# A change to a kernel

A Trainium2 kernel in raw Bass. Each change is traced through the code before it is run; then its result is given, and at the end why.

## The inputs

From the reference program:

~~~python
kernel_name = 'mk_conv_preact_d2_conv_nchw8_r2_1a1ac5'
~~~

The reference program's inputs, by name, type and shape:

~~~text
x: float32 [2, 8, 256, 512]
L0_conv_Wq: float32 [8, 256, 256]
L0_conv_bq: float32 [8, 256]
L0_conv_q_conv_w: float32 [8, 8, 1, 7]
L0_conv_q_conv_b: float32 [8]
L0_conv_Wk: float32 [8, 256, 256]
L0_conv_bk: float32 [8, 256]
L0_conv_k_conv_w: float32 [8, 8, 1, 7]
L0_conv_k_conv_b: float32 [8]
L0_conv_Wv: float32 [8, 256, 256]
L0_conv_bv: float32 [8, 256]
L0_conv_v_conv_w: float32 [8, 8, 1, 7]
L0_conv_v_conv_b: float32 [8]
L0_conv_Wo: float32 [8, 256, 256]
L0_conv_bo: float32 [8, 256]
L0_conv_o_conv_w: float32 [8, 8, 1, 1]
L0_conv_o_conv_b: float32 [8]
L1_conv_weight: float32 [8, 8, 3, 3]
L1_conv_bias: float32 [8]
~~~

## The kernel

This version passes the check below. Parts that the changes do not touch are left out, as marked.

~~~python
import math
from contextlib import ExitStack
import numpy as np
import concourse.bass as bass
from concourse import mybir
FP32 = mybir.dt.float32
BF16 = mybir.dt.bfloat16
ALU = mybir.AluOpType
ACT = mybir.ActivationFunctionType
AX = mybir.AxisListType
B, C, F, W = 2, 8, 256, 512
P = 128
HEADS = 8
DH = F // HEADS
GROUPS = 4
CPG = C // GROUPS
FH = F // P
QKV = 3 * F
TAPS = 7
PAD = TAPS // 2
# ... lines 21 to 27 stand in the diff
OR = KR - 3
BLOCKS = -(-F // OR)
def sphere_taps():
    polar = np.linspace(1.0 / (2 * F), 1.0 - 1.0 / (2 * F), F) * np.pi
    sin_p, cos_p = np.sin(polar), np.cos(polar)
    scale = np.pi / F
    taps = [dict() for _ in range(F)]
    for ky in range(3):
        for kx in range(3):
            dx, dy = (kx - 1) * scale, (ky - 1) * scale
            radial, height = sin_p + cos_p * dy, -cos_p + sin_p * dy
            shift = np.arctan2(dx, radial) / (2 * np.pi) * W
            row = np.arctan2(np.sqrt(radial ** 2 + dx ** 2), -height) / np.pi * F - 0.5
            for h in range(F):
                y0, x0 = int(np.floor(row[h])), int(np.floor(shift[h]))
                wy, wx = row[h] - y0, shift[h] - x0
                for yy, cy in ((y0, 1 - wy), (y0 + 1, wy)):
                    for xx, cx in ((x0, 1 - wx), (x0 + 1, wx)):
                        at = taps[h].setdefault((min(max(yy, 0), F - 1), xx), {})
                        at[(ky, kx)] = at.get((ky, kx), 0.0) + cy * cx
    return taps
def sphere_plan():
    taps = sphere_taps()
    blocks, entries = [], []
    for i in range(BLOCKS):
        h0, n = OR * i, min(OR, F - OR * i)
        used = [(h, at, k) for h in range(h0, h0 + n) for at, k in taps[h].items()]
        r0 = min(min(at[0] for _, at, _ in used), F - KR)
        assert max(at[0] for _, at, _ in used) < r0 + KR
        shifts = sorted({at[1] for _, at, _ in used})
        blocks.append((h0, n, r0, shifts, len(entries)))
        for s in shifts:
            coef = np.zeros((3, 3, KR, OR))
# ... lines 61 to 64 left out
            entries.append(coef)
    e = np.stack(entries, 3)
    side = e[[0, 2]].reshape(2 * 3 * KR, -1)
    centre = e[1].reshape(3 * KR, -1)
    return blocks, np.concatenate([side, np.zeros((P - 6 * KR, side.shape[1]))]).astype(np.float32), \
        np.concatenate([centre, np.zeros((P - 3 * KR, side.shape[1]))]).astype(np.float32)
SPHERE_BLOCKS, SPHERE_SIDE, SPHERE_CENTRE = sphere_plan()
ENTRIES = SPHERE_SIDE.shape[1] // OR
CHUNK = 36
CHUNKS = -(-ENTRIES // CHUNK)
SPHERE_SIDE, SPHERE_CENTRE = (np.pad(a, ((0, 0), (0, (CHUNKS * CHUNK - ENTRIES) * OR))) for a in (SPHERE_SIDE, SPHERE_CENTRE))
def sphere_runs():
    runs = []
    for i, (h0, n, r0, shifts, _) in enumerate(SPHERE_BLOCKS):
        j = runs[-1][0] if runs else None
        if runs and (n, h0 - r0, shifts) == (SPHERE_BLOCKS[j][1], SPHERE_BLOCKS[j][0] - SPHERE_BLOCKS[j][2], SPHERE_BLOCKS[j][3]):
            runs[-1] = (j, runs[-1][1] + 1)
        else:
            runs.append((i, 1))
    return runs
SPHERE_RUNS = sphere_runs()
MAX_SHIFT = max(max(abs(s) for s in blk[3]) for blk in SPHERE_BLOCKS)
PAD_L = max(-min(min(blk[3]) for blk in SPHERE_BLOCKS), 0)
PAD_R = max(max(blk[3]) for blk in SPHERE_BLOCKS)
# ... lines 89 to 100 stand in the diff
    part = np.arange(P)
    same_group = (part[:, None] % C // CPG == part[None, :] % C // CPG) / float(P // C * CPG)
    slot = np.zeros((P, KR), np.float32)
    slot[part, part % KR] = 1.0
    return {
        "ident": np.eye(P, dtype=np.float32),
        "cos": cos, "sin": sin,
        "same_group": same_group.astype(np.float32),
        "slot": slot,
        "side": SPHERE_SIDE, "centre": SPHERE_CENTRE,
    }
def allocators(nc, ctx):
    def sb(name, shape, dt=FP32):
        return ctx.enter_context(nc.sbuf_tensor(name, shape, dt))
    def ps(name, shape):
        return ctx.enter_context(nc.psum_tensor(name, shape, FP32))
    def sem(name):
        return ctx.enter_context(nc.semaphore(name))
    return sb, ps, sem
def used(n):
    return not isinstance(n, int) or n > 0
def primed(engine, sems, n):
    for s in sems:
        engine.sem_inc(s, n)
def project(nc, T, Y):
    with ExitStack() as ctx:
        sb, ps, sem = allocators(nc, ctx)
# ... lines 128 to 142 left out
        zero = sb("p_zero", [2 * PAD * C, QKV])
        w = [sb(f"p_w{s}", [P, FH, QKV]) for s in range(2)]
        wh = [sb(f"p_wh{s}", [P, FH, QKV], BF16) for s in range(2)]
        wl = [sb(f"p_wl{s}", [P, FH, QKV], BF16) for s in range(2)]
        bias = [sb(f"p_bias{s}", [P, 2, QKV // 2]) for s in range(2)]
        WT = W // P
        y = [sb(f"p_y{s}", [P, 2, QKV // 2]) for s in range(WT)]
        acc = [ps(f"p_acc{s}", [P, 2, 512]) for s in range(WT)]
# ... lines 151 to 166 left out
        acc_full = [sem(f"p_acc_full{s}") for s in range(2)]
# ... lines 168 to 172 left out
        def _(sp):
            primed(sp, y_out, 1)
            for k, (b, g) in enumerate(ORDER):
                t0 = (b * C + g * CPG) * FH
                sp.dma_start(x[:, t0:t0 + GT, :],
                             T["x"][b, g * CPG:(g + 1) * CPG].rearrange("c (f p) w -> p (c f) w", p=P)).then_inc(x_in[k], 16)
            sp.wait_ge(zero_set, 1)
            for b in range(B):
                sp.dma_start(Y[b, 0:PAD].rearrange("w c f -> (w c) f"), zero[0:PAD * C]).then_inc(zero_out, 16)
                for r0 in range(PAD + W, YROWS, 2 * PAD):
                    n = min(2 * PAD, YROWS - r0)
                    sp.dma_start(Y[b, r0:r0 + n].rearrange("w c f -> (w c) f"), zero[0:n * C]).then_inc(zero_out, 16)
# ... lines 185 to 195 left out
        def _(act):
            for cc in range(2):
                act.dma_start(w[cc][:], T["w_qkv"][cc].rearrange("(h p) n -> p h n", p=P)).then_inc(w_in[cc], 16)
                act.dma_start(bias[cc][:], T["b_qkv"][cc:cc + 1].rearrange("a (h n) -> a h n", h=2)
                              .broadcast_to([P, 2, QKV // 2])).then_inc(bias_in[cc], 16)
            act.wait_ge(dve, 3)
            nc.scalar.activation(std[:], vare[:], ACT.Sqrt).then_inc(std_ready, 1)
            for k, (b, g) in enumerate(ORDER):
                t0 = (b * C + g * CPG) * FH
                act.wait_ge(normed, k + 1)
                nc.scalar.activation(xh[:, t0:t0 + GT, :], x[:, t0:t0 + GT, :], ACT.Copy).then_inc(x_hi, 1)
            def high_part(i, cc):
                act.wait_ge(w_in[cc], 16 * (i + 1))
                act.wait_ge(acc_full[cc], 1 + i * B * WT)
                nc.scalar.activation(wh[cc][:], w[cc][:], ACT.Copy).then_inc(wh_done, 1)
            for cc in range(2):
                high_part(0, cc)
            with act.Fori(1, C // 2) as i:
                for cc in range(2):
                    act.wait_ge(w_split, 2 * i + cc - 1)
                    act.dma_start(w[cc][:], T["w_qkv"][bass.ds(2 * i + cc, 1)].rearrange("a (h p) n -> p (a h) n", p=P)).then_inc(w_in[cc], 16)
                    act.wait_ge(y_ready[WT - 1], 1 + B * (2 * i + cc - 1))
                    act.dma_start(bias[cc][:], T["b_qkv"][bass.ds(2 * i + cc, 1)].rearrange("a (h n) -> a h n", h=2)
                                  .broadcast_to([P, 2, QKV // 2])).then_inc(bias_in[cc], 16)
                    high_part(i, cc)
        @block.gpsimd
        def _(pool):
            nc.gpsimd.memset(ones[:], 1.0 / P).then_inc(ones_set, 1)
            nc.gpsimd.memset(zero[:], 0.0).then_inc(zero_set, 1)
            with pool.Fori(0, C // 2) as i:
                for cc in range(2):
                    pool.wait_ge(wh_done, 2 * i + cc + 1)
                    nc.gpsimd.tensor_tensor(wl[cc][:], w[cc][:], wh[cc][:], ALU.subtract).then_inc(w_split, 1)
        @block.vector
        def _(v):
# ... lines 231 to 241 left out
            nc.vector.tensor_tensor(dev[:], mv[:, :, 0], acc[WT - 1][:, 0, 0:B * GROUPS], ALU.subtract).then_inc(group_stats, 1)
            v.wait_ge(group_stats, B * GROUPS + 1)
            nc.vector.tensor_tensor(dev2[:], dev[:], dev[:], ALU.mult).then_inc(group_stats, 1)
# ... lines 245 to 247 left out
            nc.vector.tensor_scalar(vare[:], var[:], 1e-5, None, ALU.add).then_inc(dve, 1)
# ... lines 249 to 251 left out
            nc.vector.scalar_tensor_tensor(shift[:], mean[:], -1.0, rstd[:], ALU.mult, ALU.mult).then_inc(dve, 1)
            v.wait_ge(dve, 5)
            for k, (b, g) in enumerate(ORDER):
                t0, kg = (b * C + g * CPG) * FH, b * GROUPS + g
                nc.vector.tensor_scalar(x[:, t0:t0 + GT, :], x[:, t0:t0 + GT, :], rstd[:, kg:kg + 1], shift[:, kg:kg + 1],
                                        ALU.mult, ALU.add).then_inc(normed, 1)
            for k, (b, g) in enumerate(ORDER):
                t0 = (b * C + g * CPG) * FH
                v.wait_ge(x_hi, k + 1)
                nc.vector.tensor_tensor(xl[:, t0:t0 + GT, :], x[:, t0:t0 + GT, :], xh[:, t0:t0 + GT, :], ALU.subtract).then_inc(x_lo, 1)
            with v.Fori(0, C // 2) as i:
                for cc in range(2):
                    v.wait_ge(bias_in[cc], 16 * (i + 1))
                    for b in range(B):
                        for t in range(WT):
                            n = (i * 2 + cc) * B + b
                            v.wait_ge(acc_full[cc], 1 + (i * B + b) * WT + t + 1)
                            v.wait_ge(y_out[t], 1 + 16 * n)
                            nc.vector.tensor_tensor(y[t][:], acc[t][:, :, 0:QKV // 2], bias[cc][:], ALU.add).then_inc(y_ready[t], 1)
        @block.tensor
        def _(pe):
            primed(pe, acc_full, 1)
# ... lines 274 to 279 left out
            with pe.Fori(0, C // 2) as i:
                for cc in range(2):
                    pe.wait_ge(w_split, 2 * i + cc + 1)
                    for b in range(B):
                        pe.wait_ge(x_lo, i * 2 + b + 1)
                        for t in range(WT):
                            n = (i * 2 + cc) * B + b
                            pe.wait_ge(y_ready[t], 1 + n)
                            for half in range(2):
                                cols = slice(half * (QKV // 2), (half + 1) * (QKV // 2))
                                for fh in range(FH):
                                    tile = bass.ds(i * (2 * FH) + (b * C + cc) * FH + fh, 1)
                                    hi = xh[:, tile, t * P:(t + 1) * P].rearrange("p a n -> p (a n)")
                                    lo = xl[:, tile, t * P:(t + 1) * P].rearrange("p a n -> p (a n)")
                                    out = acc[t][:, half, 0:QKV // 2]
                                    nc.tensor.matmul(out, hi, wh[cc][:, fh, cols], start=fh == 0, stop=False)
                                    nc.tensor.matmul(out, hi, wl[cc][:, fh, cols], start=False, stop=False)
                                    last = nc.tensor.matmul(out, lo, wh[cc][:, fh, cols], start=False, stop=fh == FH - 1)
                            last.then_inc(acc_full[cc], 1)
def convolve(nc, T, Y, QK, V):
# ... lines 300 to 325 stand in the diff
        rope_done = sem("c_rope_done")
        hi_done = sem("c_hi_done")
# ... lines 328 to 439 stand in the diff
        QT = W // P
        STEPS = HEADS * QT
        CHANNELS = 2
        UNITS = B * CHANNELS
        ITERATIONS = C // CHANNELS
        DV = DH + 1
        KROWS = 3 * DH
        SHIFTED = KROWS + 2
        PROBS = 2
        PARTS = 4
        ident = sb("a_ident", [P, P])
        ident16 = sb("a_ident16", [P, P], BF16)
        o = [sb(f"a_o{s}", [P, QT, F]) for s in range(2)]
        q = [sb(f"a_q{u}", [SHIFTED, HEADS, W], BF16) for u in range(UNITS)]
        k = [sb(f"a_k{u}", [SHIFTED, HEADS, W], BF16) for u in range(UNITS)]
        v = [sb(f"a_v{s}", [P, QT, F]) for s in range(2)]
        vp = [sb(f"a_vp{s}", [P, QT * HEADS, DV + DH], BF16) for s in range(2)]
        wo = [sb(f"a_wo{s}", [P, FH, F]) for s in range(CHANNELS)]
# ... lines 458 to 467 left out
        row = [ps(f"a_row{s}", [P, W]) for s in range(2)]
        col = [ps(f"a_col{s}", [P, W]) for s in range(2)]
        mix = [ps(f"a_mix{s}", [P, QT, DV]) for s in range(2)]
        turned = ps("a_turned", [2 * HEADS, W])
        out = ps("a_out", [P, W])
# ... lines 473 to 508 left out
        def pipeline(engine, ops):
# ... lines 510 to 513 left out
            with engine.Fori(0, ITERATIONS - 1) as i:
# ... lines 515 to 520 left out
                for f in at[t]:
                    f(ITERATIONS - 1)
        def steps(first, emit, kinds=range(QT)):
            return [(STEPS * u + first + t, lambda i, u=u, t=t: emit(i, u, t // QT, t % QT))
                    for u in range(UNITS) for t in range(STEPS) if t % QT in kinds]
        def heads(first, emit):
            return [(STEPS * u + first + QT * h, lambda i, u=u, h=h: emit(i, u, h)) for u in range(UNITS) for h in range(HEADS)]
        def units(first, emit):
            return [(STEPS * u + first, lambda i, u=u: emit(i, u)) for u in range(UNITS)]
        def tails(first, emit, kinds=range(2 * FH)):
            return [(STEPS * u + first + 2 * j, lambda i, u=u, j=j: emit(i, u, j)) for u in range(UNITS) for j in kinds]
        block = ctx.enter_context(nc.Block())
        @block.sync
        def _(sp):
            sp.dma_start(ident[:], T["ident"]).then_inc(const_in, 16)
            def load(i):
                for u in range(UNITS):
# ... lines 538 to 544 stand in the diff
                    if used(unit - 1):
                        sp.wait_ge(v_lo, unit - 1)
                    sp.dma_start(v[u % 2][:], V[s, bass.ds(c, 1), 0:W].rearrange("a (t p) f -> p (a t) f", p=P)).then_inc(v_in[u % 2], 16)
                    if s == B - 1:
                        if used(unit - UNITS + 1):
                            sp.wait_ge(out_kept, 2 * FH * (unit - UNITS + 1))
                        sp.dma_start(wo[u // B][:], T["w_o"][bass.ds(c, 1)].rearrange("a (h p) f -> p (a h) f", p=P)).then_inc(wo_in[u // B], 16)
                        sp.dma_start(bo[u // B][:], T["b_o"][bass.ds(c, 1)].rearrange("a p h -> p (a h)")).then_inc(wo_in[u // B], 16)
            load(0)
            with sp.Fori(1, ITERATIONS) as i:
                load(i)
        @block.tensor
        def _(pe):
            pe.wait_ge(const_in, 16)
            pe.wait_ge(ident16_set, 1)
            pe.wait_ge(ones_set, UNITS)
            def row_scores(i, u, h, qt):
# ... lines 562 to 568 left out
            def turn_max(i, u):
# ... lines 570 to 573 left out
                for qt in range(QT):
                    last = nc.tensor.matmul(turned[:, qt * P:(qt + 1) * P], maxparts[u][:, :, qt], ident16[:], start=True, stop=True)
# ... lines 576 to 584 left out
            def mix_step(i, u, h, qt):
# ... lines 586 to 594 left out
                for kt in range(QT):
                    vpart = vp[u % 2][:, kt * HEADS + h, :]
                    nc.tensor.matmul(mix[h % 2][:, qt, :], ph[h % PARTS][:, kt, at], vpart[:, 0:DV], start=kt == 0, stop=False)
                    nc.tensor.matmul(mix[h % 2][:, qt, 0:DH], ph[h % PARTS][:, kt, at], vpart[:, DV:], start=False, stop=False)
# ... lines 599 to 621 left out
        def _(ve):
# ... lines 623 to 626 left out
            for s in range(2):
                nc.vector.memset(vp[s][:, :, DH:DV], 1.0).then_inc(ones_set, 1)
# ... lines 629 to 632 left out
            def split_max(i, u):
                unit = UNITS * i + u
                high, low = (maxparts[u][:, n * HEADS:(n + 1) * HEADS, :].rearrange("p h t -> p (h t)") for n in range(2))
                ve.wait_ge(max_done, STEPS * (unit + 1))
                nc.vector.tensor_copy(high, negmax[u][:]).then_inc(max_hi, 1)
                ve.wait_ge(max_hi, unit + 1)
                nc.vector.tensor_tensor(low, negmax[u][:], high, ALU.subtract).then_inc(max_split, 1)
# ... lines 640 to 643 left out
            def low_part(i, u, h, kt):
                head = HEADS * (UNITS * i + u) + h
                ve.wait_ge(hi_act, HI_ACT * head + kt + 1)
                nc.vector.tensor_tensor(pl[h % PARTS][:, kt, :], prob[h % PROBS][:, kt, :], ph[h % PARTS][:, kt, :],
                                        ALU.subtract).then_inc(lo_dve, 1)
            def invert(i, u, h):
                ve.wait_ge(mixed, QT * (HEADS * (UNITS * i + u) + h + 1))
                nc.vector.reciprocal(inverse[h % 2][:].unsqueeze(2), mix[h % 2][:, :, DH:DV]).then_inc(inverted, 1)
            def norm(i, u, h):
# ... lines 653 to 656 left out
                nc.vector.tensor_tensor(o[u % 2][:, :, h * DH:(h + 1) * DH], mix[h % 2][:, :, 0:DH],
                                        inverse[h % 2][:].unsqueeze(2).broadcast_to([P, QT, DH]), ALU.mult).then_inc(normed, 1)
# ... lines 659 to 661 left out
        def _(act):
            act.wait_ge(ones_set, UNITS + 2)
            def v_high(i, u):
# ... lines 665 to 668 left out
                nc.scalar.activation(vp[u % 2][:, :, 0:DH], v[u % 2][:].rearrange("p t (h d) -> p (t h) d", d=DH), ACT.Copy).then_inc(v_hi, 1)
            def keep_max(i, u):
                unit = UNITS * i + u
                act.wait_ge(max_turned, unit + 1)
                nc.scalar.activation(maxrows[u][:], turned[:], ACT.Copy).then_inc(max_kept, 1)
# ... lines 674 to 686 left out
            def high_part(i, u, h, kt):
                head = HEADS * (UNITS * i + u) + h
                act.wait_ge(exp_done, QT * head + kt + 1)
                nc.scalar.activation(ph[h % PARTS][:, kt, :], prob[h % PROBS][:, kt, :], ACT.Copy).then_inc(hi_act, 1)
            def keep_out(i, u, j):
                unit = UNITS * i + u
                act.wait_ge(out_full, 2 * FH * unit + j + 1)
                if j < FH:
                    nc.scalar.activation(oT[:, j, :], out[:], ACT.Copy).then_inc(out_kept, 1)
                else:
                    if used(unit):
                        act.wait_ge(z_stored[j - FH], 16 * unit)
                    nc.scalar.activation(z[j - FH][:], out[:], ACT.Identity, bias=bo[u // B][:, j - FH:j - FH + 1]).then_inc(out_kept, 1)
# ... lines 700 to 710 left out
        def _(pool):
            def v_low(i, u):
                pool.wait_ge(v_hi, UNITS * i + u + 1)
                nc.gpsimd.tensor_tensor(vp[u % 2][:, :, DV:], v[u % 2][:].rearrange("p t (h d) -> p (t h) d", d=DH),
                                        vp[u % 2][:, :, 0:DH], ALU.subtract).then_inc(v_lo, 1)
            def low_part(i, u, h, kt):
# ... lines 717 to 721 left out
                nc.gpsimd.tensor_tensor(pl[h % PARTS][:, kt, :], prob[h % PROBS][:, kt, :], ph[h % PARTS][:, kt, :],
                                        ALU.subtract).then_inc(lo_pool, 1)
            pipeline(pool, units(EXP - 1, v_low) + steps(EXP + 2, low_part, kinds=(1, 2, 3)))
def residual(nc, T, Z, X1, S):
    with ExitStack() as ctx:
        sb, ps, sem = allocators(nc, ctx)
        NB = F // KR
        U = 4
# ... lines 730 to 741 left out
        consts_in = sem("r_consts_in")
# ... lines 743 to 745 left out
        acc_full = sem("r_acc_full")
# ... lines 747 to 757 left out
        def before(b, i, s):
            return b * NB + i * U + s
        @block.sync
        def _(sp):
            sp.wait_ge(wzero, 1)
            for r in range(KR):
                sp.dma_start(wmix[r * C:(r + 1) * C, r * C:(r + 1) * C], T["w_mix"]).then_inc(consts_in, 16)
                sp.dma_start(bmix[r * C:(r + 1) * C], T["b_mix"]).then_inc(consts_in, 16)
            sp.dma_start(group[:], T["same_group"]).then_inc(consts_in, 16)
            for b in range(B):
                with sp.Fori(0, NB // U) as i:
                    for s in range(U):
                        rows = bass.ds((i * U + s) * KR, KR)
                        sp.wait_ge(acc_full, U + before(b, i, s) - U + 1)
                        sp.dma_start(z[s][:], Z[b, rows].rearrange("h c w -> (h c) w")).then_inc(z_in[s], 16)
                        sp.wait_ge(x1_ready, U + before(b, i, s) - U + 1)
                        sp.dma_start(x[s][:],
                                     T["x"][b, :, rows].rearrange("c h w -> h c w")).then_inc(x_in[s], 16)
# ... lines 776 to 779 left out
        def _(pe):
            primed(pe, [acc_full], U)
            pe.wait_ge(consts_in, 16 * NCONST)
            for b in range(B):
                with pe.Fori(0, NB // U) as i:
                    for s in range(U):
                        pe.wait_ge(z_in[s], 16 * (b * (NB // U) + i + 1))
                        pe.wait_ge(x1_ready, U + before(b, i, s) - U + 1)
                        nc.tensor.matmul(acc[s][:], wmix[:], z[s][:], start=True, stop=True).then_inc(acc_full, 1)
# ... lines 789 to 794 left out
        def _(v):
            primed(v, [x1_ready], U)
            v.wait_ge(consts_in, 16 * NCONST)
            for b in range(B):
                with v.Fori(0, NB // U) as i:
                    for s in range(U):
                        turn = b * (NB // U) + i
                        v.wait_ge(acc_full, U + before(b, i, s) + 1)
                        v.wait_ge(x_in[s], 16 * (turn + 1))
                        v.wait_ge(x1_stored[s], U + 16 * STORES * turn)
                        nc.vector.scalar_tensor_tensor(x1[s][:], acc[s][:], bmix[:], x[s][:], ALU.add, ALU.add).then_inc(x1_ready, 1)
                        v.wait_ge(x1_ready, U + before(b, i, s) + 1)
                        nc.vector.bn_stats(stats[:, b, bass.ds(i * U + s, 1), :].rearrange("p a n -> p (a n)"), x1[s][:]).then_inc(stats_done, 1)
# ... lines 808 to 812 left out
            nc.vector.tensor_tensor(small[:, 1, :], mv[:, :, 0], sums[:, 0, :], ALU.subtract).then_inc(dve, 1)
            v.wait_ge(dve, 2)
            nc.vector.tensor_tensor(small[:, 2, :], small[:, 1, :], small[:, 1, :], ALU.mult).then_inc(dve, 1)
            v.wait_ge(summed, 2)
            nc.vector.tensor_scalar(small[:, 4, :], sums[:, 1, :], 1e-5, None, ALU.add).then_inc(dve, 1)
# ... lines 818 to 820 left out
            nc.vector.scalar_tensor_tensor(out[:, :, 1], small[:, 0, :], -1.0, out[:, :, 0], ALU.mult, ALU.mult).then_inc(dve, 1)
        @block.scalar
        def _(act):
            primed(act, x1_stored, U)
            for b in range(B):
                with act.Fori(0, NB // U) as i:
                    for s in range(U):
                        rows = bass.ds((i * U + s) * KR, KR)
                        act.wait_ge(x1_ready, U + before(b, i, s) + 1)
# ... lines 830 to 839 left out
def sphere(nc, T, X1, S, out):
    with ExitStack() as ctx:
        sb, ps, sem = allocators(nc, ctx)
        M = OR * C
# ... lines 844 to 852 left out
        bias = sb("s_bias", [M, 1])
# ... lines 854 to 862 left out
        consts_in = sem("s_consts_in")
# ... lines 864 to 872 left out
        acc_full = [sem(f"s_acc_full{s}") for s in range(B)]
# ... lines 874 to 892 left out
        def _(sp):
            sp.dma_start(side[:], T["side"]).then_inc(consts_in, 16)
            sp.dma_start(centre[:], T["centre"]).then_inc(consts_in, 16)
            sp.dma_start(slot[:], T["slot"]).then_inc(consts_in, 16)
            for kx in range(3):
                for ky in range(3):
                    to = w_centre if kx == 1 else w_side
                    p0 = (ky if kx == 1 else kx // 2 * 3 + ky) * KR
                    sp.dma_start(to[p0:p0 + KR], T["w_sphere"][kx, ky:ky + 1].broadcast_to([KR, C, C])).then_inc(consts_in, 16)
            for r in range(OR):
                sp.dma_start(bias[r * C:(r + 1) * C], T["b_sphere"]).then_inc(consts_in, 16)
            sp.dma_start(norm[:], S).then_inc(consts_in, 16)
# ... lines 905 to 923 left out
        def _(act):
            act.wait_ge(consts_in, 16 * NCONST)
            with act.Fori(0, CHUNKS) as i:
                for o in range(C):
                    act.wait_ge(made_full, i * C + o + 1)
                    nc.scalar.activation(mat_h[:, bass.ds(i * CHUNK, CHUNK), o::C].rearrange("p e h -> p (e h)"),
                                         made[o % 4][:], ACT.Copy).then_inc(mat_hi, 1)
            for at, h0, n, r0, shifts, e0 in blocks(act):
                c0, cols = span(shifts)
                for b in range(B):
                    act.wait_ge(raw_in[b], 16 * (at + 1))
                    act.wait_ge(xl_done[b], at)
                    nc.scalar.activation(xn[b][:, 0:cols], raw[b][:, 0:cols], ACT.Identity, bias=norm[:, b, 1:2],
                                         scale=norm[:, b, 0:1]).then_inc(xn_done[b], 1)
                    act.wait_ge(xn_done[b], at + 1)
                    act.wait_ge(acc_full[b], at)
                    nc.scalar.activation(xh[b][:, 0:cols], xn[b][:, 0:cols], ACT.Copy).then_inc(xh_done[b], 1)
        @block.vector
        def _(v):
            primed(v, [mat_lo], MADE)
            v.wait_ge(consts_in, 16 * NCONST)
            for o in range(C):
                for k, w_, l_ in ((KS, w_side, l_side), (KC, w_centre, l_centre)):
                    nc.vector.tensor_tensor(l_[0:k, o, :].rearrange("p (s c) -> p s c", c=C),
                                            w_[0:k, o, :].unsqueeze(1).broadcast_to([k, KR, C]),
                                            slot[0:k].unsqueeze(2).broadcast_to([k, KR, C]), ALU.mult).then_inc(l_ready, 1)
            with v.Fori(0, CHUNKS) as i:
                for o in range(C):
                    v.wait_ge(mat_hi, i * C + o + 1)
                    at = bass.ds(i * CHUNK, CHUNK)
                    nc.vector.tensor_tensor(mat_l[:, at, o::C].rearrange("p e h -> p (e h)"), made[o % 4][:],
                                            mat_h[:, at, o::C].rearrange("p e h -> p (e h)"), ALU.subtract).then_inc(mat_lo, 1)
            for at, h0, n, r0, shifts, e0 in blocks(v):
                c0, cols = span(shifts)
                for b in range(B):
                    v.wait_ge(xh_done[b], at + 1)
                    nc.vector.tensor_tensor(xl[b][:, 0:cols], xn[b][:, 0:cols], xh[b][:, 0:cols], ALU.subtract).then_inc(xl_done[b], 1)
                for b in range(B):
                    v.wait_ge(acc_full[b], at + 1)
                    v.wait_ge(res_in[b], 16 * (at + 1))
                    v.wait_ge(y_stored[b], 16 * at)
                    nc.vector.scalar_tensor_tensor(y[b][0:n * C], acc[b][0:n * C, :], bias[0:n * C], res[b][0:n * C],
                                                   ALU.add, ALU.add).then_inc(y_ready[b], 1)
        @block.tensor
        def _(pe):
            pe.wait_ge(l_ready, 2 * C)
            with pe.Fori(0, CHUNKS) as i:
                for o in range(C):
                    pe.wait_ge(mat_lo, MADE + i * C + o - MADE + 1)
                    cols = bass.ds(i * (CHUNK * OR), CHUNK * OR)
                    nc.tensor.matmul(made[o % 4][:], l_side[0:KS, o, :], side[0:KS, cols], start=True, stop=False)
                    nc.tensor.matmul(made[o % 4][:], l_centre[0:KC, o, :], centre[0:KC, cols],
                                     start=False, stop=True).then_inc(made_full, 1)
            pe.wait_ge(mat_lo, MADE + CHUNKS * C)
            for at, h0, n, r0, shifts, e0 in blocks(pe):
                for b in range(B):
                    pe.wait_ge(xl_done[b], at + 1)
                    pe.wait_ge(y_ready[b], at)
                    for j, s in enumerate(shifts):
                        c0 = s - min(shifts)
                        hi = mat_h[:, bass.ds(e0 + j, 1), :].rearrange("p a m -> p (a m)")
                        lo = mat_l[:, bass.ds(e0 + j, 1), :].rearrange("p a m -> p (a m)")
                        nc.tensor.matmul(acc[b][0:M, :], hi, xh[b][:, c0:c0 + W], start=j == 0, stop=False)
                        nc.tensor.matmul(acc[b][0:M, :], hi, xl[b][:, c0:c0 + W], start=False, stop=False)
                        last = nc.tensor.matmul(acc[b][0:M, :], lo, xh[b][:, c0:c0 + W], start=False, stop=j == len(shifts) - 1)
                    last.then_inc(acc_full[b], 1)
def program(nc, T, out):
# ... lines 991 to 997 stand in the diff
    S = dram("S", (P, B, 2))
    project(nc, T, Y)
    convolve(nc, T, Y, QK, V)
    attend(nc, T, QK, V, Z)
    residual(nc, T, Z, X1, S)
    sphere(nc, T, X1, S, out)
def kernel(**inputs):
    import concourse.bacc as bacc
    from concourse.bass_utils import run_bass_kernel_spmd as run
    a = {name: np.asarray(v) for name, v in inputs.items()}
    layer = lambda name: a["L0_conv_" + name]
    taps = np.stack([layer(n + "_conv_w")[:, :, 0, :] for n in "qkv"])
    taps = np.ascontiguousarray(taps.transpose(2, 0, 1, 3)[..., ::-1]).reshape(C, 3 * C, TAPS)
    arrays = {
        "x": a["x"],
        "w_qkv": np.concatenate([layer("W" + n).transpose(0, 2, 1) for n in "qkv"], 2),
        "b_qkv": np.concatenate([layer("b" + n) for n in "qkv"], 1),
        "taps": np.pad(taps, ((0, 0), (0, 0), (KW - TAPS, OW - 1))),
        "qkv_conv_b": np.stack([layer(n + "_conv_b") for n in "qkv"]),
        "w_o": layer("Wo").transpose(0, 2, 1),
        "b_o": layer("bo").reshape(C, FH, P).transpose(0, 2, 1),
        "w_mix": layer("o_conv_w")[:, :, 0, 0].T,
        "b_mix": layer("o_conv_b").reshape(C, 1),
        "w_sphere": a["L1_conv_weight"].transpose(3, 2, 0, 1),
        "b_sphere": a["L1_conv_bias"].reshape(C, 1),
# ... lines 1023 to 1025 left out
    T, ins = {}, {}
    for name, v in arrays.items():
        v = np.ascontiguousarray(v)
        ins["in_" + name] = v
        T[name] = nc.dram_tensor("in_" + name, v.shape, mybir.dt.from_np(v.dtype), kind="ExternalInput").ap()
    out = nc.dram_tensor("out", a["x"].shape, mybir.dt.from_np(a["x"].dtype), kind="ExternalOutput").ap()
    program(nc, T, out)
    return run(nc, [ins], core_ids=[0]).results[0]["out"]
~~~

## The check

Each version is built for the chip and then run in the instruction-level simulator with its race detector on. The run must end, and the outputs must be finite and agree with the reference within bounds. A version can fail by a data race, a semaphore race, a deadlock, NaN or inf, wrong values, a read of memory that it has not written, or a refusal by the build. The simulator fills memory that was never written with NaN and refuses most reads of bytes that still belong to an earlier tile. The race detector takes semaphore waits and drains, with what follows from them, as order. Queue order serves between TensorE's matmuls and transposes, except in the row-tile case below; on another engine it does not order a compute instruction's write after an earlier compute instruction's read, whatever the distance. It also counts as data races, when nothing orders them, two engines on one PSUM bank and 32-partition quadrant, reads included; two matmuls from different row tiles of one tiling mode into one bank and quadrant; and two Pool instructions in which different Q7 cores both read or both write the same 16 partitions, the cores being counted from each operand's start partition. A wait on an engine's compute instruction covers its earlier compute instructions. Most reads of SBUF or PSUM bytes last written under another tensor's name are refused, padding included.

## Change 1, to the kernel above

~~~diff
--- before.py
+++ after.py
@@ -21,7 +21,6 @@
 KW = P // C
 OW = KW - TAPS + 1
 WINDOWS = -(-W // OW)
-WIN_UNROLL = 4
 WPAD = WINDOWS * OW
 YROWS = WPAD + 2 * PAD
 KR = P // C
@@ -89,12 +88,15 @@
 XROW = PAD_L + W + PAD_R
 def rope_tables():
     inv = (np.float32(1.0) / np.float32(10000.0) ** (np.arange(0, DH, 2, dtype=np.float32) / np.float32(DH))).astype(np.float32)
-    angle = (np.arange(W, dtype=np.float32)[:, None] * inv[None, :]).astype(np.float32)
+    angle = (np.arange(WPAD, dtype=np.float32)[:, None] * inv[None, :]).astype(np.float32)
     cos = np.repeat(np.cos(angle.astype(np.float64)), 2, -1).T
     sin = np.repeat(np.sin(angle.astype(np.float64)), 2, -1).T
     sin = sin * np.where(np.arange(DH) % 2 == 0, -1.0, 1.0)[:, None]
     scale = 1.0 / math.sqrt(F)
-    out = [np.tile(np.stack([t * scale, t], 1), (P // DH, 1, 1)).astype(np.float32) for t in (cos, sin)]
+    out = []
+    for t in (cos, sin):
+        t = np.tile(np.stack([t * scale, t], 1), (P // DH, 1, 1)).reshape(P, 2, 1, 2, WPAD // 2)
+        out.append(np.repeat(t, FH, 2).transpose(0, 3, 1, 2, 4).reshape(P, 2, -1).astype(np.float32))
     return out
 def constants():
     cos, sin = rope_tables()
@@ -300,26 +302,36 @@
     with ExitStack() as ctx:
         sb, ps, sem = allocators(nc, ctx)
         KF = 2 * FH
+        SLOTS = 4
+        RW = WINDOWS // 4
+        BR = WINDOWS // RW
+        ROUNDS = B * BR
+        CW = 2 * RW * OW
+        OI = C // 4
+        LEAD = 2
+        gate = sb("c_gate", [1, 2])
         band = sb("c_band", [P, 3, C * OW])
-        qk = sb("c_qk", [P, KF, C, WPAD])
-        qk_bias = sb("c_qk_bias", [P, 2, FH, C])
+        qk = sb("c_qk", [P, 2, C, KF, CW])
+        qk_bias = sb("c_qk_bias", [P, KF, C])
         v_bias = sb("c_v_bias", [C * OW, 1])
-        cos = sb("c_cos", [P, 2, W])
-        sin = sb("c_sin", [P, 2, W])
-        win = [sb(f"c_win{s}", [P, QKV]) for s in range(WIN_UNROLL)]
-        vout = [sb(f"c_v{s}", [C * OW, F]) for s in range(WIN_UNROLL)]
-        turned = [sb(f"c_turned{s}", [P, KF, W]) for s in range(2)]
-        hi = [sb(f"c_hi{s}", [P, KF, W], BF16) for s in range(2)]
-        lo = [sb(f"c_lo{s}", [P, KF, W], BF16) for s in range(2)]
-        acc_qk = [ps(f"c_acc_qk{s}", [P, 512]) for s in range(WIN_UNROLL)]
-        acc_v = [ps(f"c_acc_v{s}", [P, 512]) for s in range(WIN_UNROLL)]
-        band_zero = sem("c_band_zero")
+        cos = sb("c_cos", [P, 2, KF * CW])
+        sin = sb("c_sin", [P, 2, KF * CW])
+        win = [sb(f"c_win{s}", [P, QKV]) for s in range(SLOTS)]
+        vout = [sb(f"c_v{s}", [C * OW, F]) for s in range(SLOTS)]
+        straight = [sb(f"c_straight{s}", [P, OI, KF, CW]) for s in range(2)]
+        turned = [sb(f"c_turned{s}", [P, OI, KF, CW]) for s in range(2)]
+        hi = [sb(f"c_hi{s}", [P, OI, KF, CW], BF16) for s in range(2)]
+        lo = [sb(f"c_lo{s}", [P, OI, KF, CW], BF16) for s in range(2)]
+        acc_qk = [ps(f"c_acc_qk{s}", [P, 512]) for s in range(SLOTS)]
+        acc_v = [ps(f"c_acc_v{s}", [P, 512]) for s in range(SLOTS)]
         consts_in = sem("c_consts_in")
-        win_in = [sem(f"c_win_in{s}") for s in range(WIN_UNROLL)]
-        acc_full = [sem(f"c_acc_full{s}") for s in range(WIN_UNROLL)]
-        qk_read = [sem(f"c_qk_read{s}") for s in range(WIN_UNROLL)]
-        v_read = [sem(f"c_v_read{s}") for s in range(WIN_UNROLL)]
-        v_stored = [sem(f"c_v_stored{s}") for s in range(WIN_UNROLL)]
+        win_in = [sem(f"c_win_in{s}") for s in range(SLOTS)]
+        acc_full = sem("c_acc_full")
+        qk_read = sem("c_qk_read")
+        v_read = sem("c_v_read")
+        v_stored = [sem(f"c_v_stored{s}") for s in range(SLOTS)]
+        item_taken = sem("c_item_taken")
+        gated = sem("c_gated")
         turn_done = sem("c_turn_done")
         sin_done = sem("c_sin_done")
         cos_done = sem("c_cos_done")
@@ -328,112 +340,179 @@
         lo_done = sem("c_lo_done")
         hi_stored = [sem(f"c_hi_stored{s}") for s in range(2)]
         lo_stored = [sem(f"c_lo_stored{s}") for s in range(2)]
-        TURNS = WINDOWS // WIN_UNROLL
         NCONST = KW + 2 * FH + 1 + 2
         block = ctx.enter_context(nc.Block())
+        def freed(r, j):
+            before = j - SLOTS if j >= SLOTS else (RW - 1 - j) // SLOTS * SLOTS + j - RW
+            return SLOTS + r * RW + before + 1
+        def uses(r, j):
+            return r * len(range(j % SLOTS, RW, SLOTS)) + j // SLOTS
+        def item(r, x):
+            return 2 * (r - LEAD) + x
+        def flat(tile):
+            return tile[:].rearrange("p o k w -> p o (k w)")
         @block.sync
         def _(sp):
             for w in range(KW):
                 sp.dma_start(band[w * C:(w + 1) * C].rearrange("c k (o w) -> c (k o) w", w=OW),
                              T["taps"][:, :, KW - 1 - w:KW - 1 - w + OW]).then_inc(consts_in, 16)
-            for kind in range(2):
-                for fh in range(FH):
-                    sp.dma_start(qk_bias[:, kind, fh, :],
-                                 T["qkv_conv_b"][kind:kind + 1].broadcast_to([P, C])).then_inc(consts_in, 16)
+            for kf in range(KF):
+                sp.dma_start(qk_bias[:, kf, :],
+                             T["qkv_conv_b"][kf // FH:kf // FH + 1].broadcast_to([P, C])).then_inc(consts_in, 16)
             sp.dma_start(v_bias[:],
                          T["qkv_conv_b"][2].rearrange("(o w a) -> o w a", w=1, a=1).broadcast_to([C, OW, 1])).then_inc(consts_in, 16)
             sp.dma_start(cos[:], T["cos"]).then_inc(consts_in, 16)
             sp.dma_start(sin[:], T["sin"]).then_inc(consts_in, 16)
             for b in range(B):
-                with sp.Fori(0, WINDOWS // WIN_UNROLL) as i:
-                    for s in range(WIN_UNROLL):
-                        sp.wait_ge(acc_full[s], 1 + b * TURNS + i)
-                        sp.dma_start(win[s][:], Y[b, bass.ds((i * WIN_UNROLL + s) * OW, KW)].rearrange("w c f -> (w c) f")
-                                     ).then_inc(win_in[s], 16)
+                with sp.Fori(0, BR) as i:
+                    for j in range(RW):
+                        sp.wait_ge(acc_full, freed(b * BR + i, j))
+                        sp.dma_start(win[j % SLOTS][:], Y[b, bass.ds((i * RW + j) * OW, KW)].rearrange("w c f -> (w c) f")
+                                     ).then_inc(win_in[j % SLOTS], 16)
         @block.tensor
         def _(pe):
-            primed(pe, acc_full, 1)
+            primed(pe, [acc_full], SLOTS)
             pe.wait_ge(consts_in, 16 * NCONST)
-            for b in range(B):
-                with pe.Fori(0, WINDOWS // WIN_UNROLL) as i:
-                    for s in range(WIN_UNROLL):
-                        pe.wait_ge(win_in[s], 16 * (b * TURNS + i + 1))
-                        pe.wait_ge(qk_read[s], 1 + b * TURNS + i)
-                        pe.wait_ge(v_read[s], 1 + b * TURNS + i)
-                        for kf in range(KF):
-                            nc.tensor.matmul(acc_qk[s][:, kf * C * OW:(kf + 1) * C * OW], win[s][:, kf * P:(kf + 1) * P],
-                                             band[:, kf // FH, :], start=True, stop=True)
-                        nc.tensor.matmul(acc_v[s][0:C * OW, 0:F], band[:, 2, :], win[s][:, 2 * F:3 * F],
-                                         start=True, stop=True).then_inc(acc_full[s], 1)
+            with pe.Fori(0, ROUNDS) as r:
+                for j in range(RW):
+                    s = j % SLOTS
+                    pe.wait_ge(win_in[s], 16 * (uses(r, j) + 1))
+                    pe.wait_ge(qk_read, freed(r, j))
+                    pe.wait_ge(v_read, freed(r, j))
+                    for kf in range(KF):
+                        nc.tensor.matmul(acc_qk[s][:, kf * C * OW:(kf + 1) * C * OW], win[s][:, kf * P:(kf + 1) * P],
+                                         band[:, kf // FH, :], start=True, stop=True)
+                    nc.tensor.matmul(acc_v[s][0:C * OW, 0:F], band[:, 2, :], win[s][:, 2 * F:3 * F],
+                                     start=True, stop=True).then_inc(acc_full, 1)
         @block.vector
         def _(v):
-            primed(v, qk_read, 1)
+            primed(v, [qk_read, rope_done, lo_done], SLOTS)
+            nc.vector.memset(gate[:], 0.0).then_inc(gated, 1)
+            v.wait_ge(gated, 1)
             v.wait_ge(consts_in, 16 * NCONST)
-            for b in range(B):
-                if b:
-                    v.wait_ge(lo_done, b * C)
-                with v.Fori(0, WINDOWS // WIN_UNROLL) as i:
-                    for s in range(WIN_UNROLL):
-                        v.wait_ge(acc_full[s], 1 + b * TURNS + i + 1)
-                        w0 = (i * WIN_UNROLL + s) * OW
-                        nc.vector.tensor_tensor(
-                            qk[:, :, :, bass.ds(w0, OW)].rearrange("p a o w -> p (a o) w"),
-                            acc_qk[s][:, 0:KF * C * OW].rearrange("p (a w) -> p a w", w=OW),
-                            qk_bias[:].rearrange("p k f (o w) -> p (k f o) w", w=1).broadcast_to([P, KF * C, OW]),
-                            ALU.add).then_inc(qk_read[s], 1)
-                for s in range(WIN_UNROLL):
-                    v.wait_ge(qk_read[s], 1 + (b + 1) * TURNS)
-                for o in range(C):
-                    n = b * C + o
-                    if n >= 2:
-                        v.wait_ge(rope_done, n - 1)
-                    nc.vector.stream_shuffle(turned[n % 2][:], qk[:, :, o, 0:W], [d ^ 1 for d in range(32)]).then_inc(turn_done, 1)
-                    v.wait_ge(sin_done, n + 1)
-                    v.wait_ge(cos_done, n + 1)
-                    nc.vector.tensor_tensor(qk[:, :, o, 0:W], qk[:, :, o, 0:W], turned[n % 2][:], ALU.add).then_inc(rope_done, 1)
-                    v.wait_ge(hi_done, n + 1)
-                    if n >= 2:
-                        v.wait_ge(lo_stored[n % 2], 16 * (n // 2))
-                    nc.vector.tensor_tensor(lo[n % 2][:], qk[:, :, o, 0:W], hi[n % 2][:], ALU.subtract).then_inc(lo_done, 1)
+            def windows(r, js):
+                for j in js:
+                    v.wait_ge(acc_full, SLOTS + r * RW + j + 1)
+                    nc.vector.tensor_tensor(
+                        qk[:, bass.ds((r >> 1) & 1, 1), :, :, bass.ds((r & 1) * (RW * OW) + j * OW, OW)].rearrange("p a o k w -> p k (a o) w"),
+                        acc_qk[j % SLOTS][:, 0:KF * C * OW].rearrange("p (k o w) -> p k o w", k=KF, w=OW),
+                        qk_bias[:].unsqueeze(3).broadcast_to([P, KF, C, OW]), ALU.add).then_inc(qk_read, 1)
+            def turn(r, x):
+                v.wait_ge(item_taken, item(r, x) + 1)
+                v.wait_ge(rope_done, SLOTS + item(r, x) - 1)
+                nc.vector.tensor_copy(gate[:, 1:2], gate[:, 0:1]).then_inc(gated, 1)
+                nc.vector.stream_shuffle(flat(turned[x]), flat(straight[x]), [d ^ 1 for d in range(32)]).then_inc(turn_done, 1)
+            def add(r, x):
+                v.wait_ge(sin_done, item(r, x) + 1)
+                v.wait_ge(cos_done, item(r, x) + 1)
+                nc.vector.tensor_tensor(flat(straight[x]), flat(straight[x]), flat(turned[x]), ALU.add).then_inc(rope_done, 1)
+            def low(r, x):
+                v.wait_ge(hi_done, item(r, x) + 1)
+                v.wait_ge(lo_stored[x], SLOTS + 16 * OI * (r - LEAD))
+                nc.vector.tensor_tensor(flat(lo[x]), flat(straight[x]), flat(hi[x]), ALU.subtract).then_inc(lo_done, 1)
+            def full_round(r, first=False, convolving=True):
+                turn(r, 0)
+                if not first:
+                    add(r - 1, 1)
+                if convolving:
+                    if not first:
+                        v.wait_ge(item_taken, item(r, 0))
+                    windows(r, range(0, 4))
+                if not first:
+                    low(r - 1, 1)
+                if convolving:
+                    windows(r, range(4, 8))
+                turn(r, 1)
+                add(r, 0)
+                if convolving:
+                    windows(r, range(8, 11))
+                low(r, 0)
+                if convolving:
+                    windows(r, range(11, RW))
+            with v.Fori(0, LEAD) as r:
+                windows(r, range(RW))
+            full_round(LEAD, first=True)
+            with v.Fori(LEAD + 1, ROUNDS) as r:
+                full_round(r)
+            with v.Fori(ROUNDS, ROUNDS + LEAD) as r:
+                full_round(r, convolving=False)
+            add(ROUNDS + LEAD - 1, 1)
+            low(ROUNDS + LEAD - 1, 1)
         @block.gpsimd
         def _(pool):
-            for b in range(B):
-                for o in range(C):
-                    n = b * C + o
-                    tab = [t[:].rearrange("p k (a w) -> p k a w", a=1).broadcast_to([P, 2, FH, W]) for t in (cos, sin)]
-                    pool.wait_ge(turn_done, n + 1)
-                    mine = qk[:, :, o, 0:W].rearrange("p (k f) w -> p k f w", k=2)
-                    nc.gpsimd.tensor_tensor(mine, mine, tab[0], ALU.mult).then_inc(cos_done, 1)
-                    other = turned[n % 2][:].rearrange("p (k f) w -> p k f w", k=2)
-                    nc.gpsimd.tensor_tensor(other, other, tab[1], ALU.mult).then_inc(sin_done, 1)
+            for first in range(LEAD, ROUNDS + LEAD, 2):
+                tables = [t[:, (first - LEAD) // 2 % 2:(first - LEAD) // 2 % 2 + 1].broadcast_to([P, OI, KF * CW]) for t in (cos, sin)]
+                with pool.Fori(first, first + 2) as r:
+                    for x in range(2):
+                        pool.wait_ge(turn_done, item(r, x) + 1)
+                        nc.gpsimd.tensor_tensor(flat(straight[x]), flat(straight[x]), tables[0], ALU.mult).then_inc(cos_done, 1)
+                        nc.gpsimd.tensor_tensor(flat(turned[x]), flat(turned[x]), tables[1], ALU.mult).then_inc(sin_done, 1)
         @block.scalar
         def _(act):
-            primed(act, v_read + v_stored, 1)
+            primed(act, [v_read] + v_stored + hi_stored + lo_stored, SLOTS)
             act.wait_ge(consts_in, 16 * NCONST)
-            for b in range(B):
-                with act.Fori(0, WINDOWS // WIN_UNROLL) as i:
-                    for s in range(WIN_UNROLL):
-                        act.wait_ge(acc_full[s], 1 + b * TURNS + i + 1)
-                        act.wait_ge(v_stored[s], 1 + 16 * (b * TURNS + i))
-                        nc.scalar.activation(vout[s][:], acc_v[s][0:C * OW, 0:F], ACT.Identity, bias=v_bias[:]).then_inc(v_read[s], 1)
-                        act.wait_ge(v_read[s], 1 + b * TURNS + i + 1)
-                        act.dma_start(V[b, :, bass.ds((i * WIN_UNROLL + s) * OW, OW), :], vout[s][:]).then_inc(v_stored[s], 16)
-                for o in range(C):
-                    n = b * C + o
-                    act.wait_ge(rope_done, n + 1)
-                    if n >= 2:
-                        act.wait_ge(hi_stored[n % 2], 16 * (n // 2))
-                        act.wait_ge(lo_done, n - 1)
-                    nc.scalar.activation(hi[n % 2][:], qk[:, :, o, 0:W], ACT.Copy).then_inc(hi_done, 1)
-                    act.wait_ge(hi_done, n + 1)
-                    act.dma_start(QK[b, o, 0].rearrange("k (f p) w -> p (k f) w", p=P), hi[n % 2][:]).then_inc(hi_stored[n % 2], 16)
-                    act.wait_ge(lo_done, n + 1)
-                    act.dma_start(QK[b, o, 1].rearrange("k (f p) w -> p (k f) w", p=P), lo[n % 2][:]).then_inc(lo_stored[n % 2], 16)
-            for s in range(WIN_UNROLL):
-                act.wait_ge(v_stored[s], 1 + 16 * B * TURNS)
+            def windows(r, js):
+                for j in js:
+                    s = j % SLOTS
+                    act.wait_ge(acc_full, SLOTS + r * RW + j + 1)
+                    act.wait_ge(v_stored[s], SLOTS + 16 * uses(r, j))
+                    nc.scalar.activation(vout[s][:], acc_v[s][0:C * OW, 0:F], ACT.Identity, bias=v_bias[:]).then_inc(v_read, 1)
+                    act.wait_ge(v_read, SLOTS + r * RW + j + 1)
+                    act.dma_start(V[bass.ds((r >> 2) & 1, 1), :, bass.ds((r & 3) * (RW * OW) + j * OW, OW), :].rearrange("a o w f -> (a o) w f"),
+                                  vout[s][:]).then_inc(v_stored[s], 16)
+            def take(r, x, done):
+                act.wait_ge(qk_read, SLOTS + done)
+                act.wait_ge(lo_done, SLOTS + item(r, x) - 1)
+                nc.scalar.activation(straight[x][:].rearrange("p o k w -> p (o k w)"),
+                                     qk[:, bass.ds(((r - LEAD) >> 1) & 1, 1), bass.ds((r & 1) * (2 * OI) + x * OI, OI)].rearrange("p a o k w -> p (a o k w)"),
+                                     ACT.Copy).then_inc(item_taken, 1)
+            def store(r, x, part, parts, stored):
+                b, half, o = ((r - LEAD) >> 2) & 1, ((r - LEAD) >> 1) & 1, (r & 1) * (2 * OI) + x * OI
+                for m in range(OI):
+                    act.dma_start(QK[bass.ds(b, 1), bass.ds(o + m, 1), part, :, :, bass.ds(half * CW, CW)].rearrange("a o k (f p) w -> p (a o k f) w", p=P),
+                                  parts[x][:, m]).then_inc(stored[x], 16)
+            def high(r, x):
+                act.wait_ge(rope_done, SLOTS + item(r, x) + 1)
+                act.wait_ge(hi_stored[x], SLOTS + 16 * OI * (r - LEAD))
+                nc.scalar.activation(flat(hi[x]), flat(straight[x]), ACT.Copy).then_inc(hi_done, 1)
+                act.wait_ge(hi_done, item(r, x) + 1)
+                store(r, x, 0, hi, hi_stored)
+            def store_low(r, x):
+                act.wait_ge(lo_done, SLOTS + item(r, x) + 1)
+                store(r, x, 1, lo, lo_stored)
+            def full_round(r, done, first=False, convolving=True):
+                if not first:
+                    high(r - 1, 1)
+                if convolving:
+                    windows(r, range(0, 4))
+                take(r, 1, done)
+                if not first:
+                    store_low(r - 1, 1)
+                if convolving:
+                    windows(r, range(4, 8))
+                high(r, 0)
+                if convolving:
+                    windows(r, range(8, RW))
+                store_low(r, 0)
+            with act.Fori(0, LEAD) as r:
+                windows(r, range(RW))
+            take(LEAD, 0, LEAD * RW)
+            full_round(LEAD, LEAD * RW, first=True)
+            take(LEAD + 1, 0, (LEAD + 1) * RW)
+            with act.Fori(LEAD + 1, ROUNDS) as r:
+                full_round(r, r * RW)
+                take(r + 1, 0, r * RW + RW)
+            with act.Fori(ROUNDS, ROUNDS + LEAD - 1) as r:
+                full_round(r, ROUNDS * RW, convolving=False)
+                take(r + 1, 0, ROUNDS * RW)
+            full_round(ROUNDS + LEAD - 1, ROUNDS * RW, convolving=False)
+            high(ROUNDS + LEAD - 1, 1)
+            store_low(ROUNDS + LEAD - 1, 1)
+            for s in range(SLOTS):
+                act.wait_ge(v_stored[s], SLOTS + 16 * uses(ROUNDS, s))
             for s in range(2):
-                act.wait_ge(hi_stored[s], 16 * B * C // 2)
-                act.wait_ge(lo_stored[s], 16 * B * C // 2)
+                act.wait_ge(hi_stored[s], SLOTS + 16 * OI * ROUNDS)
+                act.wait_ge(lo_stored[s], SLOTS + 16 * OI * ROUNDS)
 def attend(nc, T, QK, V, Z):
     with ExitStack() as ctx:
         sb, ps, sem = allocators(nc, ctx)
@@ -538,7 +617,7 @@
                     s, c, unit = u % B, CHANNELS * i + u // B, UNITS * i + u
                     if used(unit - UNITS + 1):
                         sp.wait_ge(col_full, STEPS * (unit - UNITS + 1))
-                    src = QK[s, bass.ds(c, 1)].rearrange("a p k (h d) w -> p k (a d) h w", d=DH)
+                    src = QK[s, bass.ds(c, 1), :, :, :, 0:W].rearrange("a p k (h d) w -> p k (a d) h w", d=DH)
                     for r, (qpart, kpart) in enumerate(((0, 0), (0, 1), (1, 0))):
                         sp.dma_start(q[u][r * DH:(r + 1) * DH], src[qpart, 0]).then_inc(qk_in[u], 16)
                         sp.dma_start(k[u][r * DH:(r + 1) * DH], src[kpart, 1]).then_inc(qk_in[u], 16)
@@ -991,7 +1070,7 @@
     def dram(name, shape, dt=FP32):
         return nc.dram_tensor(name, shape, dt).ap()
     Y = dram("Y", (B, YROWS, C, QKV))
-    QK = dram("QK", (B, C, 2, 2, F, W), BF16)
+    QK = dram("QK", (B, C, 2, 2, F, WPAD), BF16)
     V = dram("V", (B, C, WPAD, F))
     Z = dram("Z", (B, F, C, W))
     X1 = dram("X1", (B, F, C, XROW))
~~~

### Trace

1. Hunks in order.
   - `WIN_UNROLL` is removed. The rope tables widen to `WPAD` and are laid out per half.
   - `convolve` is rebuilt: `qk` is `[P, 2, C, KF, CW]`, there are a new `straight` pair and a `gate`, the `turned`, `hi` and `lo` pairs are reshaped, and `acc_full`, `qk_read` and `v_read` are single counters. `item_taken` and `gated` are added; `band_zero` goes.
   - `attend` reads `QK[..., 0:W]`, and the DRAM `QK` has width `WPAD`.

2. Constants: KW=16, OW=10, WINDOWS=52, WPAD=520, RW=13, BR=4, ROUNDS=8, CW=260, OI=2, KF=4. SBUF bytes per partition: `qk` 66560, tables 16640, `win` 12288, `vout` 4096, `straight` 16640, `turned` 16640, `hi` 8320, `lo` 8320, rest about 1100. The sum is near 150.6 KB, far below the limit. PSUM is 4+4 banks, all eight. Constant DMAs are 16+4+1+2=23, and `NCONST` = 16+4+1+2 = 23.

3. Does `freed` name the last user of a slot? j=0 gives (12//4)*4+0-13 = -1, window 12 of the previous round, slot 0. j=1 gives -4, window 9, slot 1; j=2 gives window 10; j=3 gives window 11. At r=0 the thresholds are 4, 1, 2, 3, all met by the priming of 4. At r=1, j=0 the threshold is 17 = 4+13, so window 12 is finished. `uses`: slot 0 has four windows per round, the others three. Window 4 of round 1 has uses 5, so PE waits `win_in[0]` >= 96, the sixth load. Each load of a slot is issued only after the prior one was consumed, so no two loads share the count in flight. PE's reuse of both banks waits on `qk_read` and `v_read`.

4. Y rows: the last start is (3*13+12)*10 = 510, plus 16 = 526 = `YROWS`. V columns: (r&3)*130+120+10 = 520 at most, batch (r>>2)&1 is 0 for r 0..3 and 1 for r 4..7.

5. Window add operands. The output `p a o k w -> p k (a o) w` is [P,4,8,10], the PSUM input splits as k o w, and the bias broadcasts to the same shape. Three free dimensions were already used by `tensor_tensor` in the old Pool code. Merging a size-1 `a` has a precedent in `xh[:, tile, ...]` in `project`. One PSUM input only, fp32 output into SBUF.

6. Can windows overwrite a half of `qk` still to be taken? Writers use half (r>>1)&1. Round 4 writes half 0, last read by item(3,1)=3. `turn(4,0)` earlier on the Vector queue waits `item_taken` >= 5, covering items 0..4. Round 6 writes half 1, last read by item 7; the wait is >= 9. In the other direction, `take(4,0)` waits `qk_read` >= 4+39+13 = 56, so all of rounds 2 and 3 are written; `take(2,0)` waits 30 = 4+26. `take(8,0)` waits 108, the exact total.

7. Item mapping. r=2,3 handle batch 0 half 0 with channels 0..3 then 4..7; r=4,5 half 1; r=6..9 batch 1. `b`, `half` and `o` in `store` agree: r=6 gives b=1, half=0, o=0. All 520 columns of `QK` are stored. Pool tables use halves 0,1,0,1 for first=2,4,6,8. The table reshape gives [p, half, kind, fh, w], matching kf = kind*FH+fh, with the q scale in kind 0.

8. Buffer reuse by item n, with x=n%2.
   - `straight[x]`: `take` waits `lo_done` >= 4+n-1, so item n-2 was subtracted. That subtraction waited `hi_done`, which follows the Scalar read.
   - `turned[x]`: `turn` waits `rope_done` >= 4+n-1, so the add of n-2 finished; this matters because queue order alone does not order a write after a read on this engine.
   - The in-place add of `straight[x]` waits `cos_done` and `sin_done`, and Pool waited `turn_done`, so the shuffle read is finished.
   - `hi[x]`: `hi_stored` covers the DMA, and `take`'s `lo_done` wait covers the Vector read.
   - `lo[x]`: `low` waits 4+32*(r-2), both stores of the previous item in full. Two DMAs share one semaphore, but only the full sum is awaited.

9. Is `gate` ordered? The memset is waited for. Each copy reads column 0 and writes column 1. Two successive copies: in round 2 the later one follows `acc_full` of window 4, which PE gave after `qk_read` of window 0, itself after the first copy. In rounds 8 and 9, `low` waits `hi_done`, which Scalar gave after `rope_done` of an add behind the preceding copy. Ordered throughout.

10. Deadlock in round 2. Scalar evacuates windows 0..3 and takes item 1 (`lo_done` >= 4, primed). Vector turns item 0 and does windows 0..7; windows 4..7 need `v_read` of 0..3, given. Scalar does windows 4..7, then `high(2,0)` waits `rope_done` 5. Vector turns item 1 (taken), adds item 0, then windows 8..10 need `v_read` of 4..6, given. `low(2,0)` needs `hi_done` 1. Scalar window 12 needs `qk_read` of window 8, which precedes `low` on Vector. Vector windows 11 and 12 need `v_read` of 7 and 8; Scalar reaches 8 after `high`. No cycle.

11. Round 3, standing for the loop. `high(2,1)` waits `rope_done` 6; Vector's `turn(3,0)` needs item 2, taken before the loop, then adds item 1. `take(3,1)` waits `lo_done` 6; Vector's `low(2,1)` stands after windows 0..3, which need round 2's evacuations only, and its `hi_done` 2 is given. Then `turn(3,1)` needs `item_taken` 4. `take(4,0)` needs `lo_done` 7, met by `low(3,0)`, and 56 adds, which Vector completes before `turn(4,0)`.

12. Tail. Scalar runs round 8, `take(9,0)` (needs `lo_done` 17, given by `low(8,0)`), round 9, then `high(9,1)` and `store_low(9,1)`. Vector runs rounds 8 and 9, then `add(9,1)` and `low(9,1)`. Pool ends with r=9, sixteen items. Final counts: `hi_stored` 4+16*2*8 = 260, eight items of two DMAs each; `v_stored[0]` = 4+16*32. All stores finish before the block ends.

13. PSUM and Pool: Vector reads `acc_qk`, Scalar `acc_v`, always different banks, each after `acc_full`. Four start=True matmuls in one bank use disjoint columns and accumulate nothing, and the Trainium skill's PSUM page says a first-matmul flag clears bits, not data. Pool operands all start at partition 0, so each core stays on its own 16 partitions. Pool reads the tables only after `turn_done`, which follows Vector's `consts_in` wait.

14. `attend`: `src[...]` selects columns 0..511 of pitch 520; h and w were separate dimensions anyway. Columns 512..519 are written and unread.

15. No fault is found. The riskiest new access is the window add in round 4 over half 0 of `qk`; `v.wait_ge(item_taken, item(r, x) + 1)` in `turn` closes it. Remaining doubt lies in the builder's handling of shifted and masked register expressions. The forecast is a pass.

Verdict before the run: it passes the check (chance of passing: 83 in 100).

### Result

The version passed the check.

## Why change 1 passed

A near version read memory that it had not written, or went out of bounds:

~~~text
RuntimeError: Attempt to read data for sbuf tensor c_qk (id: 35) accessed memory that's potentially conflicting with
  - p_x (line 116, 
~~~

From that version to this one:

~~~diff
--- before.py
+++ after.py
@@ -465,5 +465,5 @@
                 act.wait_ge(lo_done, SLOTS + item(r, x) - 1)
                 nc.scalar.activation(straight[x][:].rearrange("p o k w -> p (o k w)"),
-                                     qk[:, bass.ds((r >> 1) & 1, 1), bass.ds((r & 1) * (2 * OI) + x * OI, OI)].rearrange("p a o k w -> p (a o k w)"),
+                                     qk[:, bass.ds(((r - LEAD) >> 1) & 1, 1), bass.ds((r & 1) * (2 * OI) + x * OI, OI)].rearrange("p a o k w -> p (a o k w)"),
                                      ACT.Copy).then_inc(item_taken, 1)
             def store(r, x, part, parts, stored):
~~~

The easiest place to break is which half of `qk` each stage addresses. `windows` writes half `(r >> 1) & 1`: rounds 0 and 1 fill half 0, rounds 2 and 3 half 1. `take` runs `LEAD` = 2 rounds later, so it must index with `r - LEAD`: `bass.ds(((r - LEAD) >> 1) & 1, 1)`. At r=2 and r=3 this gives half 0, and the first `take` waits for `qk_read` at 4 + 26 = 30, which is exactly the adds of rounds 0 and 1.

The near version used `(r >> 1) & 1` there. `take(LEAD, 0, LEAD * RW)` then read half 1, which round 2 had not yet filled, behind a wait that covers half 0 only. Its message names a read of `c_qk` conflicting with `p_x`: those bytes still belonged to `project`'s tensor. That this first `take` is the refused read is likely, since the message prints no instruction.

The later overwrite is ordered too. Round 4 rewrites half 0, last read by item 3; `turn(4, 0)` and `v.wait_ge(item_taken, item(r, 0))` wait for 5 and 4 items taken. The rule that most reads must fall on bytes written under their own tensor's name is the stated check's, shown by the message. The half arithmetic comes from the code.

On a chip. No chip run of this version is shown, and a pass in the simulator leaves that open.

The trace in hindsight. The forecast was right. Step 6 decided it: it pairs the halves written with the items that read them and recounts 30, 56 and 108. It never evaluates the index in `take` at r=2, though, and step 7 checks `b`, `half` and `o` only for `store`, so the risk shown by the near run is closed by assumption. Step 15 names the round 4 overwrite as riskiest instead. Step 11 is false in "56 adds": `take(4,0)` waits for 52 adds plus the priming of 4. The pass settles step 15's doubt about shifted and masked register expressions, as far as build and simulator go.

To carry over. When a software pipeline makes a consumer run some rounds behind its producer over a two-half buffer, evaluate both half indices at the consumer's first round and compare the half read with the writes its wait count covers.
